# A change to a kernel

A Trainium2 kernel in raw Bass. Each change is traced through the code before it is run; then its result is given, and at the end why.

## The inputs

From the reference program:

~~~python
kernel_name = 'mk_vit_tower_d1_tok_img1024_r4_e381e9'
~~~

The reference program's inputs, by name, type and shape:

~~~text
x: float32 [64, 3, 96, 96]
L0_tok_W: float32 [256, 768]
L0_tok_b: float32 [256]
L0_tok_cls_token: float32 [1, 1, 256]
L0_tok_pos_embedding: float32 [1, 37, 256]
L0_attn_Wq: float32 [256, 1024]
L0_attn_bq: float32 [1024]
L0_attn_Wk: float32 [256, 1024]
L0_attn_bk: float32 [1024]
L0_attn_Wv: float32 [256, 1024]
L0_attn_bv: float32 [1024]
L0_attn_Wo: float32 [1024, 256]
L0_attn_bo: float32 [256]
L0_ffn_q_node_w: float32 [15, 256]
L0_ffn_q_node_b: float32 [15]
L0_ffn_q_w1: float32 [16, 256, 64]
L0_ffn_q_b1: float32 [16, 64]
L0_ffn_q_w2: float32 [16, 64, 256]
L0_ffn_q_b2: float32 [16, 256]
L0_ffn_k_node_w: float32 [15, 256]
L0_ffn_k_node_b: float32 [15]
L0_ffn_k_w1: float32 [16, 256, 64]
L0_ffn_k_b1: float32 [16, 64]
L0_ffn_k_w2: float32 [16, 64, 256]
L0_ffn_k_b2: float32 [16, 256]
L0_ffn_v_node_w: float32 [15, 256]
L0_ffn_v_node_b: float32 [15]
L0_ffn_v_w1: float32 [16, 256, 64]
L0_ffn_v_b1: float32 [16, 64]
L0_ffn_v_w2: float32 [16, 64, 256]
L0_ffn_v_b2: float32 [16, 256]
~~~

## The kernel

This version passes the check below. Parts that the changes do not touch are left out, as marked.

~~~python
import concourse.bass as bass
from concourse import mybir
from contextlib import ExitStack
import numpy as np
IMAGES, CHANNELS, SIDE, PATCH, D = 64, 3, 96, 16, 256
PATCHES = (SIDE // PATCH) ** 2
PER_TILE = 3
ROWS = PER_TILE * (PATCHES + 1) + 1
TILES = -(-IMAGES // PER_TILE)
GT = 4
GROUPS = -(-TILES // GT)
TAIL = TILES - GT * (GROUPS - 1)
W = GT * ROWS
KX = CHANNELS * PATCH * PATCH // 128
KD = D // 128
HEADS, HD = 16, 64
PAIRS = HEADS // 2
INNER = HEADS * HD
TREES, LEAVES, NODES, LEAF_W, DEPTH = 3, 16, 15, 64, 4
HID = LEAVES * LEAF_W
CH = HID // 128
BIG = 2.0 ** 126
EPS = 1e-5
OFF_ROW = 0
ONE_ROW = 48
SEL_ROWS = (0, 64)
XHI, XLO = 0, GT * KX * ROWS
WT = 2 * GT * KX * ROWS
WQ = WT + 2 * KX * D
WSIZE = 2 * KD * INNER
WK, WV, WO = WQ + WSIZE, WQ + 2 * WSIZE, WQ + 3 * WSIZE
ARENA = WO + WSIZE
W1 = [0, WQ, WV]
W2 = [WSIZE, WK, WO]
STAGE = 1024
NODE_W = -1
PIECES, _at = [], 0
_HALVES = [(w, WSIZE // 2, half * STAGE, STAGE) for half in range(2) for w in (WV, WQ, WK, WO)]
_TREES = [(w, WSIZE // 2, half * STAGE, STAGE) for t in range(TREES) for w in (W1[t], W2[t]) for half in range(2)]
for _dst, _size, _off, _n in [(WT, KX * D, 0, STAGE), (WT, KX * D, STAGE, KX * D - STAGE), *_HALVES,
                              (NODE_W, KD * 128, 0, KD * 128), *_TREES]:
    PIECES.append((_at, _n, _dst, _size, _off))
    _at += _n
WT_PIECES = 2
HALF_PIECES = 4
P1_PIECES = WT_PIECES + 2 * HALF_PIECES + 1
SLOTS = 4
CONSTS = 4
CONSTS2 = 5
def first_group(g):
    return isinstance(g, int) and g == 0
def build_program(nc, x, weights, pos, tok, ident, mask, mask_bias, bv, bo, cols, e_mask, b1, b2, steer, out):
    f32, f32r, bf16 = mybir.dt.float32, mybir.dt.float32r, mybir.dt.bfloat16
    ALU, ACT, AX = mybir.AluOpType, mybir.ActivationFunctionType, mybir.AxisListType
    R = ROWS
    HW = GT * R // 2
    with ExitStack() as ctx:
        def sb(name, shape, dt=f32):
            return ctx.enter_context(nc.sbuf_tensor("sb_" + name, shape, dt))
        def sem(name):
            return ctx.enter_context(nc.semaphore(name))
        arena = sb("arena", [128, ARENA], f32r)
        node_w = sb("node_w", [128, 2, KD, 128], f32r)
        xT = sb("xT", [128, 2, KD, W], f32r)
        pairT = sb("pairT", [128, 3, 2, W], f32r)
        e_sb = sb("e_sb", [128, TREES, HID], bf16)
        b2_sb = sb("b2_sb", [128, TREES, D], f32r)
        routeT = sb("routeT", [128, W], bf16)
        selT = sb("selT", [128, W], f32r)
        bitsT = sb("bitsT", [128, W], bf16)
        steer_sb = sb("steer_sb", [128, 256], bf16)
        x_raw = sb("x_raw", [128, GT, KX * R])
        stage = sb("stage", [128, 2, STAGE])
        h_all = sb("h_all", [128, TILES, D])
        xn = sb("xn", [R, GT, D])
        q_pad = sb("q_pad", [128, 2, GT, 2, R])
        k_sb = sb("k_sb", [128, 2, W])
        v_sb = sb("v_sb", [128, 2, GT, D])
        s_sb = sb("s_sb", [R, 2, GT, 2 * R])
        bv_sb = sb("bv_sb", [R, INNER])
        bo_sb = sb("bo_sb", [R, D])
        pos_sb = sb("pos_sb", [R, D])
        mask_sb = sb("mask_sb", [R, R])
        maskb_sb = sb("maskb_sb", [R, R])
        id_sb = sb("id_sb", [128, 128])
        cols_sb = sb("cols_sb", [128, 2 * PAIRS + 3])
        stats = sb("stats", [R, GT, 6])
        mv = sb("mv", [R, GT, 2])
        bearer = sb("bearer", [R, 2])
        std = sb("std", [R, GT])
        rstd = sb("rstd", [R, GT])
        mean2 = sb("mean2", [R, TILES])
        var2 = sb("var2", [R, TILES])
        std2 = sb("std2", [R, TILES])
        rstd2 = sb("rstd2", [R, TILES])
        neg_max = sb("neg_max", [R, GT])
        row_sum = sb("row_sum", [R, GT])
        row_inv = sb("row_inv", [R, GT])
        h_stage = h_all[:, 3 * GT:5 * GT, :].rearrange("p t n -> p (t n)")
        qT = q_pad[:, :, :, :, :].rearrange("p a t b r -> p (a t b r)").rearrange("p (z k w) -> p z k w", z=2, k=KD)
        soft_in = s_sb[:, 0, 0:2, :].rearrange("p a b -> p (a b)")
        probs = s_sb[:, 0, 2:4, :].rearrange("p a b -> p (a b)")
        probsT = s_sb[:, 1, 0:2, :].rearrange("p a b -> p (a b)")
        v2 = v_sb[0:R, 0, :, :]
        out_sb = v_sb[0:R, 1, :, :]
        banks = [ctx.enter_context(nc.psum_tensor(f"bank{i}", [128, 512], f32)) for i in range(8)]
        ring = banks[0:2]
        wo_acc = banks[2:4]
        s_ps = banks[4:6]
        o_ps = banks[6:8]
        hid_ps = banks[2:5]
        down = banks[5:7]
        side = banks[7]
        consts = sem("consts")
        consts2 = sem("consts2")
        pos_ready = sem("pos_ready")
        bias_in = sem("bias_in")
        bias_step = sem("bias_step")
        bias_rows = sem("bias_rows")
        prelude = sem("prelude")
        x_loaded = [sem("x_loaded0"), sem("x_loaded1")]
        staged = [sem(f"staged{i}") for i in range(SLOTS)]
        staged2 = [sem(f"staged2_{i}") for i in range(2)]
        piece_hi = sem("piece_hi")
        piece_lo = sem("piece_lo")
        x_hi = sem("x_hi")
        x_lo = sem("x_lo")
        tok_done = sem("tok_done")
        h_ready = sem("h_ready")
        stat_step = sem("stat_step")
        var_ready = sem("var_ready")
        std_ready = sem("std_ready")
        xn_ready = sem("xn_ready")
        bo_added = sem("bo_added")
        centred = sem("centred")
        t_done = sem("t_done")
        xT_hi = sem("xT_hi")
        xT_lo = sem("xT_lo")
        v_done = sem("v_done")
        v_ready = sem("v_ready")
        q_done = sem("q_done")
        q_ready = sem("q_ready")
        k_done = sem("k_done")
        k_ready = sem("k_ready")
        s_done = sem("s_done")
        s_ready = sem("s_ready")
        o_done = sem("o_done")
        o_hi = sem("o_hi")
        o_lo = sem("o_lo")
        wo_done = sem("wo_done")
        h2_ready = sem("h2_ready")
# ... lines 152 to 173 left out
        def part(base, size, low):
            return arena[:, base + low * size:base + (low + 1) * size]
        def tok_w(k, low):
            return part(WT, KX * D, low)[:, k * D:(k + 1) * D]
        def in_w(base, k, c, n, low):
            at = c // 512 * STAGE + k * 512 + c % 512
            return part(base, KD * INNER, low)[:, at:at + n]
        def out_w(base, c, m, n, low):
            return part(base, CH * D, low)[:, c * D + m:c * D + m + n]
        def piece_dst(i, low):
            _, n, dst, size, off = PIECES[i]
            if dst == NODE_W:
                return node_w[:, low, :, :].rearrange("p k n -> p (k n)")
            return part(dst, size, low)[:, off:off + n]
        def slot(i):
            n = PIECES[i][1]
            if i >= P1_PIECES:
                at, turn = (i - P1_PIECES) % 2, (i - P1_PIECES) // 2 + 1
                return stage[:, at, 0:n], staged2[at], 16 * turn
            at = i % SLOTS
            return ([stage[:, at, 0:n]] if at < 2 else
                    [h_stage[:, (at - 2) * STAGE:(at - 2) * STAGE + n]])[0], staged[at], 16 * (i // SLOTS + 1)
        PRODUCTS = [(0, 0), (0, 1), (1, 0)]
        def tiles_of(g, lo, n):
            return bass.ds(g * GT + lo, n)
        def bank_of(nt, pair):
            return pair if nt == GT else 1
        def for_groups(eng, body):
            body(0, GT, GT)
            with eng.Fori(1, GROUPS - 2) as g:
                body(g, GT, GT)
            body(GROUPS - 2, GT, TAIL)
            body(GROUPS - 1, TAIL, 0)
        block = ctx.enter_context(nc.Block())
        @block.sync
        def _(sp):
            def load_x(g, half):
                sp.dma_start(x_raw[:, 2 * half:2 * half + 2, :],
                             x[tiles_of(g, 2 * half, 2), :, :].rearrange("t p n -> p t n")).then_inc(x_loaded[half], 16)
            def load_piece(i):
                at, n, _, _, _ = PIECES[i]
                dst, arrived, _ = slot(i)
                if i >= SLOTS:
                    sp.wait_ge(piece_lo, i + 1 - SLOTS if i < P1_PIECES else max(P1_PIECES, i - 1))
                sp.dma_start(dst, weights[:, at:at + n]).then_inc(arrived, 16)
            load_piece(0)
            load_x(0, 0)
            load_piece(1)
            load_x(0, 1)
            for i in range(WT_PIECES, SLOTS):
                load_piece(i)
            for dst, src in ((pos_sb, pos), (xn[:, 0, :], tok), (id_sb, ident), (cols_sb, cols)):
                sp.dma_start(dst[:, :], src[:, :]).then_inc(consts, 16)
            for i in range(SLOTS, P1_PIECES):
                load_piece(i)
                if i == SLOTS:
                    for dst, src in ((bo_sb, bo), (bv_sb, bv), (mask_sb, mask), (maskb_sb, mask_bias), (steer_sb, steer)):
                        sp.dma_start(dst[:, :], src[:, :]).then_inc(consts2, 16)
            with sp.Fori(1, GROUPS - 1) as g:
                sp.wait_ge(x_lo, 2 * g)
                load_x(g, 0)
                load_x(g, 1)
            sp.wait_ge(x_lo, 2 * (GROUPS - 1))
            load_x(GROUPS - 1, 0)
            sp.wait_ge(bias_rows, 16 * 3 * TREES)
            for i in range(P1_PIECES, len(PIECES)):
                load_piece(i)
            def store(g, nt):
                sp.wait_ge(out_ready, 2 * g + nt // 2)
                sp.dma_start(out[tiles_of(g, 0, nt), :, :].rearrange("t p n -> p t n"),
                             out_sb[:, 0:nt, :]).then_inc(stored, 16)
            with sp.Fori(0, GROUPS - 1) as g:
                store(g, GT)
            store(GROUPS - 1, TAIL)
            sp.wait_ge(stored, 16 * GROUPS)
        @block.gpsimd
        def _(pool):
            nc.gpsimd.memset(q_pad[:, :, :, :, :], 0.0).then_inc(prelude, 1)
            def split_biases():
                b1_raw = stage[0:TREES, 0, :]
                b2_raw = stage[:, 1, 0:TREES * D]
                b1_parts = [stage[0:TREES, 1, 0:HID // 2].bitcast(bf16), stage[0:TREES, 1, HID // 2:HID].bitcast(bf16)]
                pool.wait_ge(piece_lo, P1_PIECES)
                pool.dma_start(b1_raw, b1[:, :]).then_inc(bias_in, 16)
                pool.dma_start(b2_raw, b2[:, :]).then_inc(bias_in, 16)
                pool.dma_start(e_sb[:, :, :].rearrange("p t n -> p (t n)"), e_mask[:, :]).then_inc(bias_in, 16)
                pool.wait_ge(bias_in, 48)
                b2_all = b2_sb[:, :, :].rearrange("p t n -> p (t n)")
                low = slice(SEL_ROWS[1], 128)
                nc.gpsimd.tensor_copy(b2_all, b2_raw).then_inc(bias_step, 1)
                pool.wait_ge(bias_step, 1)
                nc.gpsimd.tensor_tensor(b2_all[low, :], b2_raw[low, :], b2_all[low, :].bitcast(f32),
                                        ALU.subtract).then_inc(bias_step, 1)
                pool.wait_ge(bias_step, 2)
                for i in range(3):
                    piece = b1_parts[i % 2]
                    if i == 2:
                        pool.wait_ge(bias_rows, 32 * TREES)
                    nc.gpsimd.tensor_copy(piece, b1_raw).then_inc(bias_step, 1)
                    pool.wait_ge(bias_step, 2 * i + 3)
                    for t in range(TREES):
                        pool.dma_start(e_sb[ONE_ROW + i:ONE_ROW + i + 1, t, :], piece[t:t + 1, :]).then_inc(bias_rows, 16)
                    if i < 2:
                        nc.gpsimd.tensor_tensor(b1_raw, b1_raw, piece, ALU.subtract).then_inc(bias_step, 1)
                        pool.wait_ge(bias_step, 2 * i + 4)
            pool.wait_ge(consts2, 16 * CONSTS2)
            def add_bo(g, nt):
                pool.wait_ge(xn_ready, g + 1)
                h = h_all[0:R, tiles_of(g, 0, nt), :]
                nc.gpsimd.tensor_tensor(h, h, bo_sb[:, :].unsqueeze(1).to_broadcast([R, nt, D]), ALU.add).then_inc(bo_added, 1)
            def x_split_lo(g, half):
                pool.wait_ge(x_hi, 2 * g + half + 1)
                n = 2 * KX * R
                nc.gpsimd.tensor_tensor(arena[:, XLO + half * n:XLO + (half + 1) * n],
                                        x_raw[:, 2 * half:2 * half + 2, :].rearrange("p t n -> p (t n)"),
                                        arena[:, XHI + half * n:XHI + (half + 1) * n].bitcast(f32),
                                        ALU.subtract).then_inc(x_lo, 1)
            add_bo(0, GT)
            x_split_lo(1, 0)
# ... lines 293 to 301 left out
            def split_piece(i):
                src, arrived, value = slot(i)
                pool.wait_ge(arrived, value)
                nc.gpsimd.tensor_copy(piece_dst(i, 0), src).then_inc(piece_hi, 1)
                pool.wait_ge(piece_hi, i + 1)
                nc.gpsimd.tensor_tensor(piece_dst(i, 1), src, piece_dst(i, 0).bitcast(f32), ALU.subtract).then_inc(piece_lo, 1)
            def normalise(g, nt):
                pool.wait_ge(rstd2_ready, g + 1)
                pool.wait_ge(t_done, KD * (GROUPS + g))
                cut = tiles_of(g, 0, nt)
                nc.gpsimd.tensor_tensor(xn[:, 0:nt, :], h_all[0:R, cut, :], mean2[:, cut].unsqueeze(2).to_broadcast([R, nt, D]),
                                        ALU.subtract).then_inc(centred, 1)
                pool.wait_ge(centred, g + 1)
                nc.gpsimd.tensor_tensor(xn[:, 0:nt, :], xn[:, 0:nt, :], rstd2[:, cut].unsqueeze(2).to_broadcast([R, nt, D]),
                                        ALU.mult).then_inc(xn_ready, 1)
            normalise(0, GT)
            per = 2
            at = P1_PIECES
            pool.wait_ge(tok_done, 2 * (GROUPS - 1) + TAIL // 2)
            for i in range(at, at + 2 * per):
                split_piece(i)
            pool.wait_ge(q_done, PAIRS * GROUPS)
            pool.wait_ge(k_done, PAIRS * GROUPS)
            for i in range(at + 2 * per, at + 5 * per):
                split_piece(i)
# ... lines 327 to 333 left out
        def _(act):
            def split_hi(i):
                src, arrived, value = slot(i)
                act.wait_ge(arrived, value)
                nc.scalar.activation(piece_dst(i, 0), src, ACT.Copy).then_inc(piece_hi, 1)
            def x_split_hi(g, half):
                act.wait_ge(x_loaded[half], 16 * (g + 1))
                if not first_group(g):
                    act.wait_ge(tok_done, 2 * g)
                n = 2 * KX * R
                nc.scalar.activation(arena[:, XHI + half * n:XHI + (half + 1) * n],
                                     x_raw[:, 2 * half:2 * half + 2, :].rearrange("p t n -> p (t n)"),
                                     ACT.Copy).then_inc(x_hi, 1)
            def root(g, nt):
                act.wait_ge(var_ready, g + 1)
                nc.scalar.activation(std[:, 0:nt], mv[:, 0:nt, 1], ACT.Sqrt).then_inc(std_ready, 1)
            def transposed_hi(n, nt):
                for k in range(KD):
                    act.wait_ge(t_done, KD * n + k + 1)
                    nc.scalar.activation(xT[:, 0, k, 0:nt * R], ring[k][:, 0:nt * R], ACT.Copy).then_inc(xT_hi, 1)
            def q_evac(g, nt, j):
                act.wait_ge(q_done, PAIRS * g + j + 1)
                if j >= 2:
                    act.wait_ge(s_done, 2 * PAIRS * g + nt // 2 * (j - 1))
                for half in range(2):
                    rows = slice(HD * half, HD * (half + 1))
                    last = nc.scalar.activation(q_pad[rows, j % 2, 0:nt, half, :],
                                                ring[0][rows, 0:nt * R].rearrange("p (t r) -> p t r", r=R),
                                                ACT.Identity, bias=cols_sb[rows, j:j + 1])
                last.then_inc(q_ready, 1)
            def o_evac_hi(g, nt, j):
                if j >= 2:
                    act.wait_ge(wo_done, PAIRS * g + j - 1)
                for tp in range(nt // 2):
                    act.wait_ge(o_done, 2 * PAIRS * g + nt // 2 * j + tp + 1)
                    for half in range(2):
                        rows = slice(HD * half, HD * (half + 1))
                        src = o_ps[tp][rows, 0:2 * HW].rearrange("p (t h r) -> p t h r", t=2, h=2)
                        last = nc.scalar.activation(
                            pairT[rows, j % 2, 0, tp * HW:(tp + 1) * HW].rearrange("p (t r) -> p t r", r=R),
                            src[:, :, half, :], ACT.Copy)
                    last.then_inc(o_hi, 1)
# ... lines 376 to 378 left out
            for i in range(2, 6):
                split_hi(i)
            root(0, GT)
            transposed_hi(0, GT)
            for i in range(6, P1_PIECES):
                split_hi(i)
            def attention(g, nt, nxt):
                for j in range(PAIRS + 3):
                    if j < PAIRS:
                        q_evac(g, nt, j)
                    if j in (1, 2) and 2 * (j - 1) < nxt:
                        x_split_hi(g + 1, j - 1)
                    if j == 3 and not first_group(g):
                        root2(g - 1, GT)
                    if j == 6 and nxt:
                        root(g + 1, nxt)
                    if j == 8:
                        transposed_hi(g + 1, nxt or GT)
                    if 2 <= j < PAIRS + 2:
                        o_evac_hi(g, nt, j - 2)
            def root2(g, nt):
                act.wait_ge(var2_ready, g + 1)
                nc.scalar.activation(std2[:, tiles_of(g, 0, nt)], var2[:, tiles_of(g, 0, nt)], ACT.Sqrt).then_inc(std2_ready, 1)
            for_groups(act, attention)
            root2(GROUPS - 1, TAIL)
            def hidden_hi(g, nt, s):
                act.wait_ge(up_done, 3 * CH * g + s + 1)
                if s >= 3:
                    act.wait_ge(down_done, 3 * CH * g + s - 2)
                nc.scalar.activation(pairT[:, s % 3, 0, 0:nt * R], hid_ps[s % 3][:, 0:nt * R], ACT.Relu).then_inc(hid_hi, 1)
            def probs_out(g, nt):
                act.wait_ge(pt_done, g + 1)
                nc.scalar.activation(probsT[:, 0:nt * R], ring[1][0:R, 0:nt * R], ACT.Copy).then_inc(pt_ready, 1)
            def ffn(g, nt, nxt, first=False):
                for s in range(TREES * CH + 2):
                    if s < TREES * CH:
                        hidden_hi(g, nt, s)
                    for tree in range(2):
                        if s == CH * (tree + 1) + 1:
                            act.wait_ge(down_done, 3 * CH * g + CH * (tree + 1))
                            for m in range(KD):
                                last = nc.scalar.activation(qT[:, tree, m, 0:nt * R], down[m][:, 0:nt * R], ACT.Copy)
# ... lines 421 to 427 left out
            def exps(g, nt):
                act.wait_ge(max_ready, g + 1)
                for t in range(nt):
                    last = nc.scalar.activation(probs[:, t * R:(t + 1) * R], soft_in[:, t * R:(t + 1) * R], ACT.Exp,
                                                bias=neg_max[:, t:t + 1], accum_out=row_sum[:, t:t + 1])
                last.then_inc(exp_ready, 1)
# ... lines 434 to 441 left out
        def _(dve):
            def split_lo(i):
                src, _, _ = slot(i)
                dve.wait_ge(piece_hi, i + 1)
                nc.vector.tensor_tensor(piece_dst(i, 1), src, piece_dst(i, 0).bitcast(f32),
                                        ALU.subtract).then_inc(piece_lo, 1)
            def x_split_lo(g, half):
                dve.wait_ge(x_hi, 2 * g + half + 1)
                n = 2 * KX * R
                nc.vector.tensor_tensor(arena[:, XLO + half * n:XLO + (half + 1) * n],
                                        x_raw[:, 2 * half:2 * half + 2, :].rearrange("p t n -> p (t n)"),
                                        arena[:, XHI + half * n:XHI + (half + 1) * n].bitcast(f32),
                                        ALU.subtract).then_inc(x_lo, 1)
            def embed(g, nt):
                for tp in range(nt // 2):
                    dve.wait_ge(tok_done, 2 * g + tp + 1)
                    nc.vector.tensor_tensor(h_all[0:R, tiles_of(g, 2 * tp, 2), :],
                                            ring[bank_of(nt, tp)][0:R, :].rearrange("p (t n) -> p t n", t=2),
                                            pos_sb[:, :].unsqueeze(1).to_broadcast([R, 2, D]), ALU.add).then_inc(h_ready, 1)
            def moments(g, nt):
                base = 0 if first_group(g) else 5 * g - 2
# ... lines 463 to 472 left out
                dve.wait_ge(stat_step, base + 2)
                nc.vector.tensor_scalar(mv[:, 0:nt, 1], mv[:, 0:nt, 1], EPS, None, ALU.add).then_inc(var_ready, 1)
            def normalise(g, nt):
                dve.wait_ge(std_ready, g + 1)
                nc.vector.reciprocal(rstd[:, 0:nt], std[:, 0:nt]).then_inc(stat_step, 1)
                dve.wait_ge(stat_step, 3 if first_group(g) else 5 * g + 1)
                if not first_group(g):
                    dve.wait_ge(t_done, KD * g)
                for t in range(nt):
                    last = nc.vector.tensor_scalar(xn[:, t, :], h_all[0:R, tiles_of(g, t, 1), :].rearrange("p t n -> p (t n)"),
                                                   mv[:, t, 0:1], rstd[:, t:t + 1], ALU.subtract, ALU.mult)
                last.then_inc(xn_ready, 1)
            def transposed_lo(n, nt):
                for k in range(KD):
                    dve.wait_ge(xT_hi, KD * n + k + 1)
                    nc.vector.tensor_tensor(xT[:, 1, k, 0:nt * R], ring[k][:, 0:nt * R],
                                            xT[:, 0, k, 0:nt * R].bitcast(f32), ALU.subtract).then_inc(xT_lo, 1)
            def v_evac(g, nt, quarter):
                if quarter >= 2:
                    dve.wait_ge(o_done, 2 * PAIRS * g + nt // 2 * (2 * quarter - 2))
                for tp in range(nt // 2):
                    dve.wait_ge(v_done, PAIRS * g + nt // 2 * quarter + tp + 1)
                    nc.vector.tensor_tensor(v_sb[0:R, quarter % 2, 2 * tp:2 * tp + 2, :],
                                            ring[bank_of(nt, tp)][0:R, :].rearrange("p (t n) -> p t n", t=2),
                                            bv_sb[:, quarter * D:(quarter + 1) * D].unsqueeze(1).to_broadcast([R, 2, D]),
                                            ALU.add).then_inc(v_ready, 1)
            def k_evac(g, nt, j):
                dve.wait_ge(k_done, PAIRS * g + j + 1)
                if j >= 2:
                    dve.wait_ge(s_done, 2 * PAIRS * g + nt // 2 * (j - 1))
                nc.vector.tensor_scalar(k_sb[:, j % 2, 0:nt * R], ring[1][:, 0:nt * R], cols_sb[:, PAIRS + j:PAIRS + j + 1],
                                        None, ALU.add).then_inc(k_ready, 1)
            def s_evac(g, nt, j):
                if j >= 2:
                    dve.wait_ge(o_done, 2 * PAIRS * g + nt // 2 * (j - 1))
                for tp in range(nt // 2):
                    dve.wait_ge(s_done, 2 * PAIRS * g + nt // 2 * j + tp + 1)
                    nc.vector.tensor_tensor(s_sb[:, j % 2, 2 * tp:2 * tp + 2, :].rearrange("p t (h r) -> p (t h) r", h=2),
                                            s_ps[tp][0:R, 0:2 * HW].rearrange("p (b r) -> p b r", r=R),
                                            mask_sb[:, :].unsqueeze(1).to_broadcast([R, 4, R]), ALU.mult).then_inc(s_ready, 1)
            def o_evac_lo(g, nt, j):
                for tp in range(nt // 2):
                    dve.wait_ge(o_hi, 2 * PAIRS * g + nt // 2 * j + tp + 1)
                    for half in range(2):
                        rows = slice(HD * half, HD * (half + 1))
                        src = o_ps[tp][rows, 0:2 * HW].rearrange("p (t h r) -> p t h r", t=2, h=2)
                        cut = slice(tp * HW, (tp + 1) * HW)
                        last = nc.vector.tensor_tensor(
                            pairT[rows, j % 2, 1, cut].rearrange("p (t r) -> p t r", r=R), src[:, :, half, :],
                            pairT[rows, j % 2, 0, cut].bitcast(f32).rearrange("p (t r) -> p t r", r=R), ALU.subtract)
                    last.then_inc(o_lo, 1)
            def residual(g, nt):
                dve.wait_ge(wo_done, PAIRS * (g + 1))
                dve.wait_ge(bo_added, g + 1)
                for tp in range(nt // 2):
                    h = h_all[0:R, tiles_of(g, 2 * tp, 2), :]
                    nc.vector.tensor_tensor(h, wo_acc[tp][0:R, :].rearrange("p (t n) -> p t n", t=2), h, ALU.add).then_inc(h2_ready, 1)
            def moments2(g, nt):
                dve.wait_ge(h2_ready, 2 * g + nt // 2)
# ... lines 532 to 542 left out
                nc.vector.tensor_copy(mean2[:, tiles_of(g, 0, nt)], mv[:, 0:nt, 0])
                nc.vector.tensor_scalar(var2[:, tiles_of(g, 0, nt)], mv[:, 0:nt, 1], EPS, None, ALU.add).then_inc(var2_ready, 1)
            def invert2(g, nt):
                dve.wait_ge(std2_ready, g + 1)
                nc.vector.reciprocal(rstd2[:, tiles_of(g, 0, nt)], std2[:, tiles_of(g, 0, nt)]).then_inc(rstd2_ready, 1)
# ... lines 548 to 552 left out
            dve.wait_ge(consts, 16 * CONSTS)
            nc.vector.tensor_tensor(pos_sb[:, :], pos_sb[:, :], xn[:, 0, :], ALU.add).then_inc(pos_ready, 1)
            dve.wait_ge(pos_ready, 1)
            embed(0, GT)
            moments(0, GT)
            for i in (4, 5):
                split_lo(i)
            normalise(0, GT)
            transposed_lo(0, GT)
            for i in range(6, P1_PIECES):
                split_lo(i)
            dve.wait_ge(consts2, 16 * CONSTS2)
            def attention(g, nt, nxt):
                for j in range(PAIRS + 3):
                    if j < PAIRS:
                        if j % 2 == 0:
                            v_evac(g, nt, j // 2)
                        if j == 5 and nxt:
                            embed(g + 1, nxt)
                        k_evac(g, nt, j)
                    if j == 0 and not first_group(g):
                        residual(g - 1, GT)
                    if j == 2 and not first_group(g):
                        moments2(g - 1, GT)
                    if j == 4 and not first_group(g):
                        invert2(g - 1, GT)
                    if j == 8:
                        transposed_lo(g + 1, nxt or GT)
                    if 1 <= j < PAIRS + 1:
                        s_evac(g, nt, j - 1)
                    if 2 <= j < PAIRS + 2:
                        o_evac_lo(g, nt, j - 2)
                    if j == 5 and nxt:
                        moments(g + 1, nxt)
                    if j == 6 and nxt:
                        normalise(g + 1, nxt)
# ... lines 589 to 592 left out
            def route_bits(g, nt):
                dve.wait_ge(score_done, g + 1)
                nc.vector.tensor_scalar(bitsT[:, 0:nt * R], side[:, 0:nt * R], cols_sb[:, 2 * PAIRS:2 * PAIRS + 1], 0.0,
                                        ALU.add, ALU.is_ge).then_inc(bits_ready, 1)
            def route(g, nt):
                for n, (dst, src) in enumerate(((routeT, ring[1]), (selT, side))):
                    dve.wait_ge(count_done, 2 * g + n + 1)
                    nc.vector.tensor_scalar(dst[:, 0:nt * R], src[:, 0:nt * R], cols_sb[:, 2 * PAIRS + 1 + n:2 * PAIRS + 2 + n],
                                            None, ALU.is_ge).then_inc(route_ready, 1)
            def hidden_lo(g, nt, s):
                dve.wait_ge(hid_hi, 3 * CH * g + s + 1)
                nc.vector.scalar_tensor_tensor(pairT[:, s % 3, 1, 0:nt * R], hid_ps[s % 3][:, 0:nt * R], 0.0,
                                               pairT[:, s % 3, 0, 0:nt * R].bitcast(f32), ALU.max, ALU.subtract).then_inc(hid_lo, 1)
            def softmax_in(g, nt):
                dve.wait_ge(att_done, g + 1)
                nc.vector.scalar_tensor_tensor(soft_in[:, 0:nt * R].rearrange("p (t r) -> p t r", r=R),
                                               ring[0][0:R, 0:nt * R].rearrange("p (t r) -> p t r", r=R), float(D) ** -0.5,
                                               maskb_sb[:, :].unsqueeze(1).to_broadcast([R, nt, R]),
                                               ALU.mult, ALU.add).then_inc(soft_step, 1)
                dve.wait_ge(soft_step, 3 * g + 1)
                nc.vector.tensor_reduce(row_inv[:, 0:nt], soft_in[:, 0:nt * R].rearrange("p (t r) -> p t r", r=R),
                                        AX.X, ALU.max).then_inc(soft_step, 1)
                dve.wait_ge(soft_step, 3 * g + 2)
                nc.vector.tensor_scalar(neg_max[:, 0:nt], row_inv[:, 0:nt], -1.0, None, ALU.mult).then_inc(max_ready, 1)
# ... lines 617 to 657 left out
        def _(pe):
            def embed(g, nt):
                for t in range(nt):
                    if t % 2 == 0:
                        pe.wait_ge(x_lo, 2 * g + t // 2 + 1)
                    for k in range(KX):
                        for n, (a, b) in enumerate(PRODUCTS):
                            at = (XLO if a else XHI) + t * KX * R + k * R
                            last = nc.tensor.matmul(ring[bank_of(nt, t // 2)][0:R, t % 2 * D:(t % 2 + 1) * D], arena[:, at:at + R],
                                                    tok_w(k, b), start=(k == n == 0), stop=(k == KX - 1 and n == 2),
                                                    skip_group_check=True)
                    if t % 2:
                        last.then_inc(tok_done, 1)
            def turn(n, nt):
                pe.wait_ge(xn_ready, n + 1)
                for k in range(KD):
                    for t in range(nt):
                        last = nc.tensor.transpose(ring[k][:, t * R:(t + 1) * R], xn[:, t, k * 128:(k + 1) * 128],
                                                   id_sb[0:R, 0:R])
                    last.then_inc(t_done, 1)
            def values(g, nt, quarter):
                if quarter == 0:
                    pe.wait_ge(xT_lo, KD * (g + 1))
                for t in range(nt):
                    bank = bank_of(nt, t // 2)
                    if t % 2 == 0 and quarter:
                        pe.wait_ge(k_ready if bank else q_ready, PAIRS * g + 2 * quarter)
                    n = 0
                    for k in range(KD):
# ... lines 687 to 693 left out
            def project(g, nt, j, bank, base, done):
                n = 0
                for k in range(KD):
                    for a, b in PRODUCTS:
                        last = nc.tensor.matmul(ring[bank][:, 0:nt * R], in_w(base, k, 128 * j, 128, a),
                                                xT[:, b, k, 0:nt * R], start=(n == 0), stop=(n == 5))
                        n += 1
                last.then_inc(done, 1)
            def scores(g, nt, j):
                pe.wait_ge(q_ready, PAIRS * g + j + 1)
                pe.wait_ge(k_ready, PAIRS * g + j + 1)
                for t in range(nt):
                    if t % 2 == 0:
                        if j:
                            pe.wait_ge(s_ready, 2 * PAIRS * g + nt // 2 * (j - 1) + t // 2 + 1)
                    last = nc.tensor.matmul(s_ps[t // 2][0:R, t % 2 * 2 * R:(t % 2 + 1) * 2 * R],
                                            k_sb[:, j % 2, t * R:(t + 1) * R],
                                            q_pad[:, j % 2, t, :, :].rearrange("p h r -> p (h r)"),
                                            start=True, stop=True, skip_group_check=True)
                    if t % 2:
                        last.then_inc(s_done, 1)
            def mix(g, nt, j):
                pe.wait_ge(v_ready, PAIRS * g + nt // 2 * (j // 2 + 1))
                for t in range(nt):
                    if t % 2 == 0:
                        pe.wait_ge(s_ready, 2 * PAIRS * g + nt // 2 * j + t // 2 + 1)
                        if j:
                            pe.wait_ge(o_lo, 2 * PAIRS * g + nt // 2 * (j - 1) + t // 2 + 1)
                    last = nc.tensor.matmul(o_ps[t // 2][:, t % 2 * 2 * R:(t % 2 + 1) * 2 * R],
                                            v_sb[0:R, j // 2 % 2, t, j % 2 * 128:(j % 2 + 1) * 128],
                                            s_sb[:, j % 2, t, :], start=True, stop=True, skip_group_check=True)
                    if t % 2:
                        last.then_inc(o_done, 1)
            def project_out(g, nt, j):
                pe.wait_ge(o_lo, 2 * PAIRS * g + nt // 2 * (j + 1))
                if j == 0 and not first_group(g):
                    pe.wait_ge(h2_ready, 2 * g)
                for t in range(nt):
                    for n, (a, b) in enumerate(PRODUCTS):
                        last = nc.tensor.matmul(wo_acc[t // 2][0:R, t % 2 * D:(t % 2 + 1) * D],
                                                pairT[:, j % 2, a, t * R:(t + 1) * R], out_w(WO, j, 0, D, b),
                                                start=(j == 0 and n == 0 and t % 2 == 0),
                                                stop=(j == PAIRS - 1 and n == 2), skip_group_check=True)
                last.then_inc(wo_done, 1)
            def node_scores(g, nt):
                pe.wait_ge(xT_lo, KD * (GROUPS + g + 1))
                n = 0
                for k in range(KD):
                    for a, b in PRODUCTS:
                        last = nc.tensor.matmul(side[:, 0:nt * R], node_w[:, a, k, :], xT[:, b, k, 0:nt * R],
                                                start=(n == 0), stop=(n == 5))
                        n += 1
                last.then_inc(score_done, 1)
            def path_counts(g, nt):
                pe.wait_ge(bits_ready, g + 1)
                nc.tensor.matmul(ring[1][:, 0:nt * R], steer_sb[:, 0:128], bitsT[:, 0:nt * R],
                                 start=True, stop=True).then_inc(count_done, 1)
                nc.tensor.matmul(side[:, 0:nt * R], steer_sb[:, 128:256], bitsT[:, 0:nt * R],
                                 start=True, stop=True).then_inc(count_done, 1)
            pe.wait_ge(piece_lo, WT_PIECES)
            embed(0, GT)
            pe.wait_ge(consts, 16 * CONSTS)
            turn(0, GT)
            pe.wait_ge(prelude, 1)
            def attention(g, nt, nxt):
                for j in range(PAIRS + 3):
                    if first_group(g) and j in (0, PAIRS // 2):
                        pe.wait_ge(piece_lo, WT_PIECES + (HALF_PIECES if j else 0) + 3)
                    if first_group(g) and j in (3, 3 + PAIRS // 2):
                        pe.wait_ge(piece_lo, WT_PIECES + (HALF_PIECES if j > 3 else 0) + 4)
                    if j < PAIRS:
                        if j % 2 == 0:
                            values(g, nt, j // 2)
                        if j == 5 and nxt:
                            pe.wait_ge(q_ready, PAIRS * g + j)
                            pe.wait_ge(k_ready, PAIRS * g + j)
                            embed(g + 1, nxt)
                        if j % 2 == 0 and nt == GT:
                            pe.wait_ge(v_ready, PAIRS * g + j + 1)
                        elif j == 5 and nxt == GT:
                            pe.wait_ge(h_ready, 2 * (g + 1) + 1)
                        elif j:
                            pe.wait_ge(q_ready, PAIRS * g + j)
                        project(g, nt, j, 0, WQ, q_done)
                        if j % 2 == 0:
                            pe.wait_ge(v_ready, PAIRS * g + nt // 2 * (j // 2 + 1))
                        elif j == 5 and nxt:
                            pe.wait_ge(h_ready, 2 * (g + 1) + nxt // 2)
                        else:
                            pe.wait_ge(k_ready, PAIRS * g + j)
                        project(g, nt, j, 1, WK, k_done)
                    if j == 8:
                        pe.wait_ge(q_ready, PAIRS * (g + 1))
                        pe.wait_ge(k_ready, PAIRS * (g + 1))
                        turn(g + 1, nxt or GT)
                    if 1 <= j < PAIRS + 1:
                        scores(g, nt, j - 1)
                    if 2 <= j < PAIRS + 2:
                        mix(g, nt, j - 2)
                    if j >= 3:
                        project_out(g, nt, j - 3)
# ... lines 795 to 838 left out
            def attend(g, nt):
                pe.wait_ge(down_q, 2 * (g + 1))
                for t in range(nt):
                    for k in range(KD):
                        last = nc.tensor.matmul(ring[0][0:R, t * R:(t + 1) * R], qT[:, 0, k, t * R:(t + 1) * R],
                                                qT[:, 1, k, t * R:(t + 1) * R], start=(k == 0), stop=(k == KD - 1),
                                                skip_group_check=True)
                last.then_inc(att_done, 1)
            def turn_probs(g, nt):
                pe.wait_ge(exp_ready, g + 1)
                for t in range(nt):
                    last = nc.tensor.transpose(ring[1][0:R, t * R:(t + 1) * R], probs[:, t * R:(t + 1) * R], id_sb[0:R, 0:R])
                last.then_inc(pt_done, 1)
            def weigh(g, nt):
                pe.wait_ge(pt_ready, g + 1)
                pe.wait_ge(down_v, g + 1)
                for t in range(nt):
                    last = nc.tensor.matmul(ring[t // 2][0:R, t % 2 * D:(t % 2 + 1) * D], probsT[:, t * R:(t + 1) * R],
                                            v2[:, t, :], start=True, stop=True, skip_group_check=True)
                    if t % 2:
                        last.then_inc(av_done, 1)
# ... lines 860 to 896 left out
def launch_arrays(i):
# ... lines 898 to 905 left out
    def chunks(w):
        return w.reshape(-1, 128, w.shape[1]).transpose(1, 0, 2).reshape(128, -1)
    def by_halves(w):
        return w.reshape(KD, 128, 2, 512).transpose(1, 2, 0, 3).reshape(128, -1)
    def padded(w, rows):
        return np.concatenate([w, np.zeros((rows - w.shape[0],) + w.shape[1:], w.dtype)])
# ... lines 912 to 925 left out
    pos[0, :patch_rows] = np.tile(p[1:], (PER_TILE, 1))
# ... lines 927 to 957 left out
    return dict(
        x=xt.reshape(TILES, 128, -1), weights=weights, pos=pos[0], tok=pos[1], ident=np.eye(128, dtype=f),
        mask=np.where(same, f(HD ** -0.5), f(0)), mask_bias=np.where(same, f(0), f(-1e30)),
        bv=np.tile(i["L0_attn_bv"], (ROWS, 1)), bo=np.tile(i["L0_attn_bo"], (ROWS, 1)), cols=cols.astype(f),
        e_mask=e_mask.reshape(128, -1).astype(bf), b1=np.stack([i[f"L0_ffn_{c}_b1"].reshape(-1) for c in trees]),
        b2=b2.reshape(128, -1), steer=steer.reshape(128, -1).astype(bf))
def kernel(**inputs):
# ... lines 965 to 968 left out
    args = {k: nc.dram_tensor(k, a.shape, mybir.dt.from_np(a.dtype), kind="ExternalInput").ap() for k, a in arrays.items()}
    out = nc.dram_tensor("out", (TILES, ROWS, D), mybir.dt.float32, kind="ExternalOutput").ap()
# ... lines 971 to 976 left out
~~~

## The check

Each version is built for the chip and then run in the instruction-level simulator with its race detector on. The run must end, and the outputs must be finite and agree with the reference within bounds. A version can fail by a data race, a semaphore race, a deadlock, NaN or inf, wrong values, a read of memory that it has not written, or a refusal by the build. The simulator fills memory that was never written with NaN and refuses most reads of bytes that still belong to an earlier tile. The race detector takes semaphore waits and drains, with what follows from them, as order. Queue order serves between TensorE's matmuls and transposes, except in the row-tile case below; on another engine it does not order a compute instruction's write after an earlier compute instruction's read, whatever the distance. It also counts as data races, when nothing orders them, two engines on one PSUM bank and 32-partition quadrant, reads included; two matmuls from different row tiles of one tiling mode into one bank and quadrant; and two Pool instructions in which different Q7 cores both read or both write the same 16 partitions, the cores being counted from each operand's start partition. A wait on an engine's compute instruction covers its earlier compute instructions. Most reads of SBUF or PSUM bytes last written under another tensor's name are refused, padding included.

## Change 1, to the kernel above

~~~diff
--- before.py
+++ after.py
@@ -45,6 +45,7 @@
 HALF_PIECES = 4
 P1_PIECES = WT_PIECES + 2 * HALF_PIECES + 1
 SLOTS = 4
+EARLY = P1_PIECES + 4
 CONSTS = 4
 CONSTS2 = 5
 def first_group(g):
@@ -70,13 +71,13 @@
         bitsT = sb("bitsT", [128, W], bf16)
         steer_sb = sb("steer_sb", [128, 256], bf16)
         x_raw = sb("x_raw", [128, GT, KX * R])
-        stage = sb("stage", [128, 2, STAGE])
+        x_flat = x_raw[:, :, :].rearrange("p t n -> p (t n)")
         h_all = sb("h_all", [128, TILES, D])
         xn = sb("xn", [R, GT, D])
-        q_pad = sb("q_pad", [128, 2, GT, 2, R])
-        k_sb = sb("k_sb", [128, 2, W])
+        q_pad = sb("q_pad", [128, 2, 2, GT, 2, R], f32r)
+        k_high = sb("k_high", [128, 2, W], f32r)
         v_sb = sb("v_sb", [128, 2, GT, D])
-        s_sb = sb("s_sb", [R, 2, GT, 2 * R])
+        s_sb = sb("s_sb", [128, 2, GT, 2 * R])
         bv_sb = sb("bv_sb", [R, INNER])
         bo_sb = sb("bo_sb", [R, D])
         pos_sb = sb("pos_sb", [R, D])
@@ -97,10 +98,13 @@
         row_sum = sb("row_sum", [R, GT])
         row_inv = sb("row_inv", [R, GT])
         h_stage = h_all[:, 3 * GT:5 * GT, :].rearrange("p t n -> p (t n)")
-        qT = q_pad[:, :, :, :, :].rearrange("p a t b r -> p (a t b r)").rearrange("p (z k w) -> p z k w", z=2, k=KD)
-        soft_in = s_sb[:, 0, 0:2, :].rearrange("p a b -> p (a b)")
-        probs = s_sb[:, 0, 2:4, :].rearrange("p a b -> p (a b)")
-        probsT = s_sb[:, 1, 0:2, :].rearrange("p a b -> p (a b)")
+        k_low = pairT[:, 2, :, :]
+        v_stage = v_sb[:, :, :, :].rearrange("p a t n -> p a (t n)")
+        s_stage = s_sb[:, :, :, :].rearrange("p a t n -> p (a t n)")
+        qT = x_flat[:, 0:2 * KD * W].rearrange("p (z k w) -> p z k w", z=2, k=KD)
+        soft_in = s_sb[0:R, 0, 0:2, :].rearrange("p a b -> p (a b)")
+        probs = s_sb[0:R, 0, 2:4, :].rearrange("p a b -> p (a b)")
+        probsT = s_sb[0:R, 1, 0:2, :].rearrange("p a b -> p (a b)")
         v2 = v_sb[0:R, 0, :, :]
         out_sb = v_sb[0:R, 1, :, :]
         banks = [ctx.enter_context(nc.psum_tensor(f"bank{i}", [128, 512], f32)) for i in range(8)]
@@ -121,6 +125,7 @@
         x_loaded = [sem("x_loaded0"), sem("x_loaded1")]
         staged = [sem(f"staged{i}") for i in range(SLOTS)]
         staged2 = [sem(f"staged2_{i}") for i in range(2)]
+        staged3 = [sem(f"staged3_{i}") for i in range(2)]
         piece_hi = sem("piece_hi")
         piece_lo = sem("piece_lo")
         x_hi = sem("x_hi")
@@ -139,6 +144,8 @@
         v_done = sem("v_done")
         v_ready = sem("v_ready")
         q_done = sem("q_done")
+        q_hi = sem("q_hi")
+        k_hi = sem("k_hi")
         q_ready = sem("q_ready")
         k_done = sem("k_done")
         k_ready = sem("k_ready")
@@ -187,12 +194,16 @@
             return part(dst, size, low)[:, off:off + n]
         def slot(i):
             n = PIECES[i][1]
-            if i >= P1_PIECES:
-                at, turn = (i - P1_PIECES) % 2, (i - P1_PIECES) // 2 + 1
-                return stage[:, at, 0:n], staged2[at], 16 * turn
-            at = i % SLOTS
-            return ([stage[:, at, 0:n]] if at < 2 else
-                    [h_stage[:, (at - 2) * STAGE:(at - 2) * STAGE + n]])[0], staged[at], 16 * (i // SLOTS + 1)
+            if i < P1_PIECES:
+                at, arrived, turn = i % SLOTS, staged, i // SLOTS + 1
+                dst = v_stage[:, at, 0:n] if at < 2 else h_stage[:, (at - 2) * STAGE:(at - 2) * STAGE + n]
+            elif i < EARLY:
+                at, arrived, turn = (i - P1_PIECES) % 2, staged2, (i - P1_PIECES) // 2 + 1
+                dst = x_flat[:, at * STAGE:at * STAGE + n]
+            else:
+                at, arrived, turn = (i - EARLY) % 2, staged3, (i - EARLY) // 2 + 1
+                dst = (v_stage[:, 1, 0:n], s_stage[:, 0:n])[at]
+            return dst, arrived[at], 16 * turn
         PRODUCTS = [(0, 0), (0, 1), (1, 0)]
         def tiles_of(g, lo, n):
             return bass.ds(g * GT + lo, n)
@@ -213,8 +224,10 @@
             def load_piece(i):
                 at, n, _, _, _ = PIECES[i]
                 dst, arrived, _ = slot(i)
-                if i >= SLOTS:
-                    sp.wait_ge(piece_lo, i + 1 - SLOTS if i < P1_PIECES else max(P1_PIECES, i - 1))
+                if SLOTS <= i < P1_PIECES:
+                    sp.wait_ge(piece_lo, i + 1 - SLOTS)
+                if P1_PIECES + 2 <= i < EARLY or i >= EARLY + 2:
+                    sp.wait_ge(piece_lo, i - 1)
                 sp.dma_start(dst, weights[:, at:at + n]).then_inc(arrived, 16)
             load_piece(0)
             load_x(0, 0)
@@ -235,8 +248,11 @@
                 load_x(g, 1)
             sp.wait_ge(x_lo, 2 * (GROUPS - 1))
             load_x(GROUPS - 1, 0)
-            sp.wait_ge(bias_rows, 16 * 3 * TREES)
-            for i in range(P1_PIECES, len(PIECES)):
+            sp.wait_ge(x_lo, 2 * (GROUPS - 1) + 1)
+            for i in range(P1_PIECES, EARLY):
+                load_piece(i)
+            sp.wait_ge(o_done, PAIRS * (2 * (GROUPS - 1) + TAIL // 2))
+            for i in range(EARLY, len(PIECES)):
                 load_piece(i)
             def store(g, nt):
                 sp.wait_ge(out_ready, 2 * g + nt // 2)
@@ -248,11 +264,11 @@
             sp.wait_ge(stored, 16 * GROUPS)
         @block.gpsimd
         def _(pool):
-            nc.gpsimd.memset(q_pad[:, :, :, :, :], 0.0).then_inc(prelude, 1)
+            nc.gpsimd.memset(q_pad[:, :, :, :, :, :].bitcast(f32), 0.0).then_inc(prelude, 1)
             def split_biases():
-                b1_raw = stage[0:TREES, 0, :]
-                b2_raw = stage[:, 1, 0:TREES * D]
-                b1_parts = [stage[0:TREES, 1, 0:HID // 2].bitcast(bf16), stage[0:TREES, 1, HID // 2:HID].bitcast(bf16)]
+                b1_raw = h_stage[0:TREES, 0:HID]
+                b2_raw = h_stage[:, STAGE:STAGE + TREES * D]
+                b1_parts = [h_stage[0:TREES, STAGE + i * HID // 2:STAGE + (i + 1) * HID // 2].bitcast(bf16) for i in range(2)]
                 pool.wait_ge(piece_lo, P1_PIECES)
                 pool.dma_start(b1_raw, b1[:, :]).then_inc(bias_in, 16)
                 pool.dma_start(b2_raw, b2[:, :]).then_inc(bias_in, 16)
@@ -351,16 +367,19 @@
                 for k in range(KD):
                     act.wait_ge(t_done, KD * n + k + 1)
                     nc.scalar.activation(xT[:, 0, k, 0:nt * R], ring[k][:, 0:nt * R], ACT.Copy).then_inc(xT_hi, 1)
-            def q_evac(g, nt, j):
+            def qk_evac_hi(g, nt, j):
                 act.wait_ge(q_done, PAIRS * g + j + 1)
                 if j >= 2:
                     act.wait_ge(s_done, 2 * PAIRS * g + nt // 2 * (j - 1))
                 for half in range(2):
                     rows = slice(HD * half, HD * (half + 1))
-                    last = nc.scalar.activation(q_pad[rows, j % 2, 0:nt, half, :],
+                    last = nc.scalar.activation(q_pad[rows, 0, j % 2, 0:nt, half, :],
                                                 ring[0][rows, 0:nt * R].rearrange("p (t r) -> p t r", r=R),
                                                 ACT.Identity, bias=cols_sb[rows, j:j + 1])
-                last.then_inc(q_ready, 1)
+                last.then_inc(q_hi, 1)
+                act.wait_ge(k_done, PAIRS * g + j + 1)
+                nc.scalar.activation(k_high[:, j % 2, 0:nt * R], ring[1][:, 0:nt * R], ACT.Identity,
+                                     bias=cols_sb[:, PAIRS + j:PAIRS + j + 1]).then_inc(k_hi, 1)
             def o_evac_hi(g, nt, j):
                 if j >= 2:
                     act.wait_ge(wo_done, PAIRS * g + j - 1)
@@ -385,7 +404,7 @@
             def attention(g, nt, nxt):
                 for j in range(PAIRS + 3):
                     if j < PAIRS:
-                        q_evac(g, nt, j)
+                        qk_evac_hi(g, nt, j)
                     if j in (1, 2) and 2 * (j - 1) < nxt:
                         x_split_hi(g + 1, j - 1)
                     if j == 3 and not first_group(g):
@@ -496,18 +515,26 @@
                                             ring[bank_of(nt, tp)][0:R, :].rearrange("p (t n) -> p t n", t=2),
                                             bv_sb[:, quarter * D:(quarter + 1) * D].unsqueeze(1).to_broadcast([R, 2, D]),
                                             ALU.add).then_inc(v_ready, 1)
-            def k_evac(g, nt, j):
-                dve.wait_ge(k_done, PAIRS * g + j + 1)
-                if j >= 2:
-                    dve.wait_ge(s_done, 2 * PAIRS * g + nt // 2 * (j - 1))
-                nc.vector.tensor_scalar(k_sb[:, j % 2, 0:nt * R], ring[1][:, 0:nt * R], cols_sb[:, PAIRS + j:PAIRS + j + 1],
-                                        None, ALU.add).then_inc(k_ready, 1)
+            def qk_evac_lo(g, nt, j):
+                dve.wait_ge(q_hi, PAIRS * g + j + 1)
+                for half in range(2):
+                    rows = slice(HD * half, HD * (half + 1))
+                    last = nc.vector.scalar_tensor_tensor(q_pad[rows, 1, j % 2, 0:nt, half, :],
+                                                          ring[0][rows, 0:nt * R].rearrange("p (t r) -> p t r", r=R),
+                                                          cols_sb[rows, j:j + 1],
+                                                          q_pad[rows, 0, j % 2, 0:nt, half, :].bitcast(f32),
+                                                          ALU.add, ALU.subtract)
+                last.then_inc(q_ready, 1)
+                dve.wait_ge(k_hi, PAIRS * g + j + 1)
+                nc.vector.scalar_tensor_tensor(k_low[:, j % 2, 0:nt * R], ring[1][:, 0:nt * R],
+                                               cols_sb[:, PAIRS + j:PAIRS + j + 1], k_high[:, j % 2, 0:nt * R].bitcast(f32),
+                                               ALU.add, ALU.subtract).then_inc(k_ready, 1)
             def s_evac(g, nt, j):
                 if j >= 2:
                     dve.wait_ge(o_done, 2 * PAIRS * g + nt // 2 * (j - 1))
                 for tp in range(nt // 2):
                     dve.wait_ge(s_done, 2 * PAIRS * g + nt // 2 * j + tp + 1)
-                    nc.vector.tensor_tensor(s_sb[:, j % 2, 2 * tp:2 * tp + 2, :].rearrange("p t (h r) -> p (t h) r", h=2),
+                    nc.vector.tensor_tensor(s_sb[0:R, j % 2, 2 * tp:2 * tp + 2, :].rearrange("p t (h r) -> p (t h) r", h=2),
                                             s_ps[tp][0:R, 0:2 * HW].rearrange("p (b r) -> p b r", r=R),
                                             mask_sb[:, :].unsqueeze(1).to_broadcast([R, 4, R]), ALU.mult).then_inc(s_ready, 1)
             def o_evac_lo(g, nt, j):
@@ -569,7 +596,7 @@
                             v_evac(g, nt, j // 2)
                         if j == 5 and nxt:
                             embed(g + 1, nxt)
-                        k_evac(g, nt, j)
+                        qk_evac_lo(g, nt, j)
                     if j == 0 and not first_group(g):
                         residual(g - 1, GT)
                     if j == 2 and not first_group(g):
@@ -706,10 +733,11 @@
                     if t % 2 == 0:
                         if j:
                             pe.wait_ge(s_ready, 2 * PAIRS * g + nt // 2 * (j - 1) + t // 2 + 1)
-                    last = nc.tensor.matmul(s_ps[t // 2][0:R, t % 2 * 2 * R:(t % 2 + 1) * 2 * R],
-                                            k_sb[:, j % 2, t * R:(t + 1) * R],
-                                            q_pad[:, j % 2, t, :, :].rearrange("p h r -> p (h r)"),
-                                            start=True, stop=True, skip_group_check=True)
+                    for n, (a, b) in enumerate(PRODUCTS):
+                        last = nc.tensor.matmul(s_ps[t // 2][0:R, t % 2 * 2 * R:(t % 2 + 1) * 2 * R],
+                                                (k_low if a else k_high)[:, j % 2, t * R:(t + 1) * R],
+                                                q_pad[:, b, j % 2, t, :, :].rearrange("p h r -> p (h r)"),
+                                                start=(n == 0), stop=(n == 2), skip_group_check=True)
                     if t % 2:
                         last.then_inc(s_done, 1)
             def mix(g, nt, j):
@@ -721,7 +749,7 @@
                             pe.wait_ge(o_lo, 2 * PAIRS * g + nt // 2 * (j - 1) + t // 2 + 1)
                     last = nc.tensor.matmul(o_ps[t // 2][:, t % 2 * 2 * R:(t % 2 + 1) * 2 * R],
                                             v_sb[0:R, j // 2 % 2, t, j % 2 * 128:(j % 2 + 1) * 128],
-                                            s_sb[:, j % 2, t, :], start=True, stop=True, skip_group_check=True)
+                                            s_sb[0:R, j % 2, t, :], start=True, stop=True, skip_group_check=True)
                     if t % 2:
                         last.then_inc(o_done, 1)
             def project_out(g, nt, j):
~~~

### Trace

1. Diff in order.
- `EARLY = P1_PIECES + 4`, which is 11 + 4 = 15; there are 23 pieces.
- `stage` goes and `x_flat` views `x_raw`. `q_pad` gains a high/low axis as f32r, `k_sb` becomes `k_high` as f32r, and `s_sb` goes from R to 128 partitions.
- `k_low` = `pairT[:, 2]`. `v_stage` and `s_stage` view `v_sb` and `s_sb`. `qT` moves to `x_flat`.
- New semaphores `staged3`, `q_hi`, `k_hi`.
- `slot`: pieces 0-10 use `v_stage` and `h_stage`; 11-14 use `x_flat`; 15-22 use `v_stage[:, 1]` and `s_stage`.
- SP: new waits on `x_lo` and `o_done`; the `bias_rows` wait is removed.
- Pool: memset through a bitcast; bias scratch moves to `h_stage`.
- ACT and DVE: `qk_evac_hi` and `qk_evac_lo` replace `q_evac` and `k_evac`.
- PE: `scores` runs three products per tile; `mix` slices `s_sb[0:R]`.

2. Sizes. R = 112, W = 448, GROUPS = 6, TAIL = 2, PAIRS = 8. `stage` frees 8192 bytes per partition. `q_pad` grows from 7168 to 14336. `k_high` equals `k_sb`, and `s_sb` keeps 7168 bytes per partition. The net is 1024 bytes less, so space is no concern.

3. Does the high/low split of q and k hold? `qk_evac_hi` writes `q_pad[rows, 0, ...]` after `q_done` and, from j = 2, after `s_done`. Then it writes `k_high`. DVE waits `q_hi`, then forms (psum + bias) - high, so ACT and DVE are never on `ring[0]` together; `k_hi` does the same for `ring[1]`. ACT on `ring[1]` beside DVE on `ring[0]` means different banks. The subtract has one PSUM tensor, one SBUF tensor and a per-partition scalar, which is legal for VectorE. PE reuses the banks after `q_ready` and `k_ready`, now posted by the last reader.

4. Is `k_low` overwritten while still read? Slot j % 2 was read by scores j-2. ACT waits `s_done` for those before posting `k_hi`, and DVE waits `k_hi`. The write is ordered through ACT. The FFN writes `pairT[:, 2]` only after all attention; `hid_hi` for s = 2 comes from an `up_done` issued by PE after the scores.

5. `scores`: each tile issues all three products with `start=(n == 0)` and finishes before the next tile opens in that bank. The Trainium skill says a first matmul clears bits over the whole bank and not data, so a completed neighbour keeps its sum. The zero halves of `q_pad` low are covered by the memset of the whole tensor, and PE waits `prelude` before attention.

6. Pieces 11-14 in `x_flat` columns 0 to 2048. SP waits `x_lo` >= 11, which is all splits (5 x 2 + 1), so `x_raw` is free. Piece 13 waits `piece_lo` >= 12, meaning piece 11 is split; piece 14 waits 13. Pool splits them after `tok_done` >= 11. No cycle appears: the loads need the splits of the embedding input and, for pieces 13 and 14, Pool's splits of pieces 11 and 12, none of which waits for a later load.

7. Pieces 15-22. SP waits `o_done` >= 8 x 11 = 88, the exact total of mixes. Pool calls `normalise(0, GT)` before any of these splits, so `turn(6)` inside the last attention is not held up by them. No deadlock here. Whether `softmax_in` can write `soft_in` before piece 22 leaves `s_stage` depends on the order in `ffn` and `finish`, which are left out.

8. Bias scratch. `b1_parts[0]` is now `h_stage` columns 1024 to 1536, which are tiles 16 and 17 of `h_all`. For i = 2 three DMAs read it and post `bias_rows` up to 144. The only printed pool wait on that count is 96. The former SP wait for `16 * 3 * TREES` is gone. `embed(4)` on DVE writes tiles 16 and 17 with a wait on `tok_done` only, which leads back to `x_lo` and not to the DMAs. On the printed lines the last three DMA reads are not ordered before that write. The call place of `split_biases` and any wait beside it lie in lines left out, so this is a strong suspicion only.

9. First use of `v_stage`: pieces 0, 4, 8 stand in `v_sb[:, 0]` and 1, 5, 9 in `v_sb[:, 1]`. DVE runs `for i in range(6, P1_PIECES): split_lo(i)` and then `attention(0)`, whose first act is `v_evac(0, GT, 0)`, writing `v_sb[0:R, 0, ...]`. Question: is the read by `split_lo(8)` of slot 0 ordered before this write? Both are on DVE, where queue order does not cover a write after an earlier read, so a wait must carry it. `split_lo(8)` posts `piece_lo` = 9.

10. Waits between them. `split_lo(9)` and `split_lo(10)` wait `piece_hi` >= 10 and 11. ACT's `split_hi(10)` waits for piece 10's arrival, and SP issued that load after `piece_lo` >= 10 + 1 - 4 = 7. That carries pieces 0-6 only. `consts2` was issued after `piece_lo` >= 1. `v_evac` waits `v_done` >= 1. On PE, j = 0 of group 0 waits `piece_lo` >= 2 + 0 + 3 = 5, and `values` waits `xT_lo` >= 2, posted by `transposed_lo(0)` before `split_lo(6)`. The omitted part of `values` is its inner matmul loop and tail; the printed quarter-0 waits give no more than this.

11. So the best count known to DVE at the write is 7, while 9 is needed. `split_lo(8)` reads 1024 columns of all 128 partitions and `v_evac` writes columns 0 to 512 of rows 0 to 111 first, so the bytes overlap. In the version before, the pieces stood in `stage`, apart from `v_sb`, and no such pair existed.

12. Does slot 1 close? `split_lo(9)` reads `v_sb[:, 1]` and posts 10. `v_evac` quarter 1 at j = 2 writes it. PE's `piece_lo` >= 9 wait stands at j = 4, and the one at j = 3 asks only 6. Slot 1 is open too.

13. `qT` over `x_flat`: ACT writes it after `down_done` for tree 0, whose matmuls use weights 11-14. The PE waits for those are in the omitted `ffn`, so nothing is concluded.

14. Weighing. The slot 0 conflict arises in group 0, on every schedule, between two DVE instructions with no wait carrying the read. The bias DMA conflict comes later and rests on unseen lines. Values themselves would likely be right. The forecast is that the race detector reports a write to `v_sb` against the staging read.

Verdict before the run: it fails with a data race (chance of passing: 10 in 100).

### Result

The version failed with a data race.

~~~text
RaceCondition: Single-core race (core 0)
WRITE(sb_v_sb) without proper synchronization with prior op READ(sb_v_sb) which is DVE instruction #32, but this WRITE is only synchronized with DVE instructions through #30.
Prior Instruction I-1313 : DVE TensorTensor wait:S[piece_hi]>=9 out=[dt.float32r@sb_arena_set+15616:[[24832, 128], [1, 1024]]] in=[dt.float32@sb_v_sb_set:[[2048, 128], [1, 1024]], dt.float32@sb_arena_set+13568:[[24832, 128], [1, 1024]]] op=AluOpType.subtract  update:S[piece_lo]++1
Current Instruction I-1320 : DVE TensorTensor wait:S[v_done]>=1 out=[dt.float32@sb_v_sb_set:[[2048, 112], [1, 512]]] in=[dt.float32@bank0_set:[[512, 112], [1, 512]], dt.float32@sb_bv_sb_set:[[1024, 112], [0, 2], [1, 256]]] op=AluOpType.add  update:S[v_ready]++1
~~~

## Trying a fix

Steps 9 to 11 found it: I-1313, DVE #32, is `split_lo(8)`; I-1320 is `v_evac(0, GT, 0)`; #30 is `split_lo(6)`, count 7. Step 12's slot 1 needs the same wait. Step 8's bias scratch, moved into `h_stage`, likely leaves a second race, mended on Pool.

~~~diff
--- before.py
+++ after.py
@@ -293,4 +293,5 @@
                         nc.gpsimd.tensor_tensor(b1_raw, b1_raw, piece, ALU.subtract).then_inc(bias_step, 1)
                         pool.wait_ge(bias_step, 2 * i + 4)
+                pool.wait_ge(bias_rows, 16 * 3 * TREES)
             pool.wait_ge(consts2, 16 * CONSTS2)
             def add_bo(g, nt):
@@ -590,4 +591,5 @@
                 split_lo(i)
             dve.wait_ge(consts2, 16 * CONSTS2)
+            dve.wait_ge(piece_lo, P1_PIECES)
             def attention(g, nt, nxt):
                 for j in range(PAIRS + 3):
~~~

Count 11 covers every first-phase low split, so both `v_sb` slots are free before `attention`. DVE needs no later work for it. Pool waits for nine DMAs it issued itself, 144 in all, and its later work then likely orders `embed(4)` behind them. No space is added and no wait cycle appears. The remaining risk is the unseen place of the `split_biases` call and the order of `softmax_in` against piece 22 in `s_stage`. Chance of passing: 77 in 100.

The patched version passed the check.

The run confirms the cure of the `v_sb` fault in the simulator; it was not run on a chip. "Step 12's slot 1 needs the same wait" is false: `q_ready` and `k_ready` already ordered it through `v_done`. For slot 0 a count of 9 would do; 11 also waits for `split_lo(9)` and `split_lo(10)`, which this fault does not need. Pool's added wait rests on left-out lines, the call place of `split_biases`, and is not proven alone.

## Why change 1 failed

The rule that decides is the check's: on VectorE queue order does not place a write after an earlier read, so either a wait must carry the increment of the read, or of a later compute instruction on that engine, directly or through other engines, or an explicit drain must stand between the two. A load's slot-reuse wait carries an older piece. Before the change, slots 0 and 1 stood in `stage`, whose bytes `v_evac` never wrote.

A chip would likely be unharmed. The Trainium skill calls the VectorE queue strict FIFO, and the same-engine hazard it measures is a read after a write, removed by one intervening instruction. `split_lo(9)` and `split_lo(10)` stand between these two.

The trace in hindsight. The forecast was right. Steps 9 to 11 decided it, with known count 7 against 9 needed.

Step 12 is false: slot 1 was already closed. Before its quarter 1 matmuls, `values` on PE waits `q_ready` and `k_ready` >= 2, which DVE posts after `split_lo(9)`. A wait on an engine's compute instruction covers its earlier compute instructions, and `v_done` carries that order back to DVE before `v_evac(0, GT, 1)` writes. Step 12 looked only at the `piece_lo` waits.

Step 8's bias conflict rested partly on the unseen call place of `split_biases`. The patched version adds a wait for 144 on Pool; whether the conflict would have been reported without it is not run. Step 13 rested on left-out `ffn` lines and concluded nothing; step 7 left the order in `ffn` and `finish` open.

To carry over. When staging moves from its own buffer into one that the same engine later writes, and that engine is not TensorE, find a wait that carries the last staging read, and count the semaphore value that the engine has really observed, itself or through other engines. The increment of a later compute instruction of the same engine carries the read as well. A first-phase load's slot-reuse wait proves only the pieces up to `SLOTS` before the one that it loads.
